# A change to a kernel

A Trainium2 kernel in raw Bass. Each change is traced through the code before it is run; then its result is given, and at the end why.

## The inputs

From the reference program:

~~~python
kernel_name = 'mk_gnn_preln_d2_gnn_r8_b4b69a'
~~~

The reference program's inputs, by name, type and shape:

~~~text
x: float32 [12500, 128]
src: int32 [200000]
dst: int32 [200000]
edge_type_460: int32 [200000]
L0_gnn_Wn_w: float32 [128, 128]
L0_gnn_Wn_b: float32 [128]
L0_gnn_Wg_w: float32 [128, 128]
L0_gnn_Wg_b: float32 [128]
L0_gnn_Wa_w: float32 [128, 128]
L0_gnn_Wa_b: float32 [128]
L1_gnn_emb_rel: float32 [460, 128]
L1_gnn_attn_fc_w: float32 [128, 384]
L1_gnn_attn_fc2_w: float32 [1, 128]
L1_gnn_loop_weight: float32 [128, 128]
~~~

## The kernel

This version passes the check below. Parts that the changes do not touch are left out, as marked.

~~~python
from contextlib import ExitStack
import concourse.bass as bass
from concourse import mybir
F32 = mybir.dt.float32
BF16 = mybir.dt.bfloat16
I32 = mybir.dt.int32
ALU = mybir.AluOpType
ACT = mybir.ActivationFunctionType
AX = mybir.AxisListType.X
P = 128
NODES, D = 12500, 128
EDGES = 200000
RELS = 460
TILES = -(-NODES // P)
NODES_P = TILES * P
PAD_NODE = NODES_P - 1
# ... lines 17 to 21 left out
ALIGN = 2 * P
SEEN = (ITEMS - TILES + 1) * P
PG = 4
PGROUPS = -(-((SEEN + TILES * (ALIGN - 1)) // ALIGN) // PG // 2) * 2
PAIRS = PGROUPS * PG
SURE = SEEN // ALIGN
SPOTS = PAIRS * ALIGN
WIDE = D + 1
# ... lines 30 to 32 left out
GROUPS = TILES // G
# ... lines 34 to 43 left out
def wait(eng, sem, value):
    if isinstance(value, int) and value <= 0:
        return
    eng.wait_ge(sem, value)
def repeat(eng, count, step):
    step(0)
    with eng.Fori(1, count) as i:
        step(i)
class Core:
    def __init__(self, nc, ctx, clears=False):
        self.nc, self.ctx = nc, ctx
        self.cleared = [] if clears else None
        if clears:
            ctx.callback(nc.all_engine_barrier)
            ctx.callback(nc.clear_and_free_semaphores, self.cleared)
    def sb(self, name, shape, dt=F32):
        return self.ctx.enter_context(self.nc.sbuf_tensor(name, shape, dt))
    def ps(self, name, shape, dt=F32):
        return self.ctx.enter_context(self.nc.psum_tensor(name, shape, dt))
    def sem(self, name):
        if self.cleared is not None:
            self.cleared.append(self.nc.alloc_semaphore(name=name))
            return self.cleared[-1]
        return self.ctx.enter_context(self.nc.semaphore(name))
def group(ap, g):
    return ap[g] if isinstance(g, int) else ap[bass.ds(g, 1)].squeeze(0)
def load_numbers(nc, engine, ap, top):
    return nc.values_load_multi_w_load_instructions(
        ap, engines=(engine,), min_val=0, max_val=top,
        skip_runtime_bounds_check_because="the numbers are kept inside their bounds where they are made")[1]
def bc(ap, shape):
    return ap.to_broadcast(shape)
def stage_constants(nc, k):
    with ExitStack() as ctx:
        c = Core(nc, ctx)
        zeroed, made = c.sem("c_zeroed"), c.sem("c_made")
        ramp = c.sb("c_ramp", [P, P], I32)
        part = c.sb("c_part", [P, 1], I32)
# ... lines 82 to 87 stand in the diff
            pool.iota(part[:], [[1, 1]], base=0, channel_multiplier=1).then_inc(zeroed, 1)
            pool.wait_ge(zeroed, 4)
            pool.affine_select(out=k.ident[:], in_=k.ident[:], compare_op=ALU.not_equal, fill=1.0,
                               base=0, pattern=[[-1, P]], channel_multiplier=1).then_inc(made, 1)
            pool.affine_select(out=k.upper[:], in_=k.upper[:], compare_op=ALU.is_gt, fill=0.0,
                               base=0, pattern=[[1, P]], channel_multiplier=-1).then_inc(made, 1)
        @block.vector
        def _(dve):
            dve.memset(k.ones[:], 1.0)
            dve.memset(k.allb[:], 1.0)
            dve.wait_ge(zeroed, 4)
            dve.tensor_copy(k.iota[:], ramp[:])
            dve.tensor_copy(k.iota_p[:], part[:])
            dve.wait_ge(made, 2)
            dve.tensor_copy(k.identb[:], k.ident[:])
def stage_load(nc, k, src, dst, typ):
    with ExitStack() as ctx:
        c = Core(nc, ctx)
        runs, run = EDGES // 1600, 1600
        assert runs * run == EDGES and runs <= P
        flat = c.sb("l_flat", [runs, run], I32)
        follower = c.sb("l_follower", [P, 1], I32)
        falls = c.sb("l_falls", [P, run])
        fell = c.sb("l_fell", [P, 1])
        total = c.ps("l_total", [P, 512])
        ready, loaded, flat_in, fallen, counted = (
            c.sem("l_" + s) for s in ("ready", "loaded", "flat_in", "fallen", "counted"))
        block = ctx.enter_context(nc.Block())
        full = EDGES // (P * P)
        whole = EDGES // P - full * P
        rest = EDGES % P
        @block.sync
        def _(sp):
            sp.dma_start(flat[:], dst.rearrange("(p j) -> p j", j=run)).then_inc(flat_in, 16)
            sp.wait_ge(ready, 4)
            with nc.allow_non_contiguous_dma("124 single numbers"):
                sp.dma_start(follower[0:runs - 1, :], dst.rearrange("(p j) -> p j", j=run)[1:runs, 0:1]).then_inc(flat_in, 16)
            for n, a in enumerate((src, dst, typ)):
# ... lines 126 to 134 left out
        def _(dve):
            for n, pad in enumerate((PAD_NODE, PAD_NODE, 0)):
                dve.memset(k.raw[:, n, full, :], pad).then_inc(ready, 1)
            dve.memset(follower[:], NODES_P).then_inc(ready, 1)
# ... lines 139 to 151 left out
def stage_sort(nc, k):
    with ExitStack() as ctx:
# ... lines 154 to 172 left out
        for turn in range(2):
            with ExitStack() as inner:
                q = Core(nc, inner, clears=True)
                (rows_made, turned, taken, digits, hots, counted, link, ranked, placed, landed, loaded, read,
                 turns) = (q.sem(f"r{turn}_" + s) for s in (
# ... lines 178 to 225 left out
                    pe.wait_ge(rows_made, 1)
                    for m in range(3 * BLOCKS):
                        n, b = divmod(m, BLOCKS)
                        if m >= 2:
                            pe.wait_ge(taken, m - 1)
                        pe.transpose(psT[:, m % 2, 0:P], rowsf[:, n, b, :], k.ident[:]).then_inc(turned, 1)
                    pe.wait_ge(rows_made, 3)
                    def count(i):
                        pe.wait_ge(hots, i + 1)
                        wait(pe, link, i)
                        pe.matmul(psC[:, 0:P], onesb[:], hot[:], start=True, stop=True).then_inc(counted, 1)
                    repeat(pe, ROWS, count)
                    def send(i):
                        pe.wait_ge(hots, ROWS + i + 1)
                        pe.wait_ge(link, ROWS + 2 + SEND_LINKS * i)
                        pe.matmul(psC[:, 0:P], onesb[:], hot[:], start=True, stop=True)
                        pe.matmul(psR[:, 0:P], k.upper[:], hot[:], start=True, stop=True).then_inc(ranked, 1)
                    repeat(pe, ROWS, send)
                @block.scalar
                def _(act):
                    for m in range(3 * BLOCKS):
                        n, b = divmod(m, BLOCKS)
                        act.wait_ge(turned, m + 1)
                        act.copy(record[:, b * P:(b + 1) * P, n], psT[:, m % 2, 0:P]).then_inc(taken, 1)
                @block.gpsimd
                def _(pool):
                    def send(i):
                        pool.wait_ge(placed, i + 1)
                        pool.sem_inc(turns, 1)
                        pool.indirect_dma_start(d, bass.IndirectOffsetOnAxis(place[:, 0:1], 0), sent[:], None
                                                ).then_inc(landed, 16)
                        pool.wait_ge(landed, 16 * (i + 1))
                        pool.sem_inc(read, 1)
                    repeat(pool, ROWS, send)
                @block.sync
                def _(sp):
# ... lines 262 to 268 stand in the diff
        rows = c.sb("e_rows", [P, 3, BLOCKS, P])
        first = c.sb("e_first", [P, BLOCKS], I32)
        turn = c.sb("e_turn", [P, 3, BLOCKS, P])
        item = c.sb("e_item", [P, 2, BLOCKS, P])
        packed = c.sb("e_packed", [P, BLOCKS, P], I32)
        digit = c.sb("e_digit", [P, 2, BLOCKS, P], I32)
        highb = c.sb("e_highb", [P, 2, BLOCKS, P], BF16)
        mask = c.sb("e_mask", [P, BLOCKS, P])
        spare = c.sb("e_spare", [P, P])
        first_tile = c.sb("e_first_tile", [P, BLOCKS])
        below = c.sb("e_below", [P, TILES, BLOCKS])
        below2 = c.sb("e_below2", [P, BLOCKS, TILES])
        count = c.sb("e_count", [P, TILES])
        last = c.sb("e_last", [P, TILES])
        item_no_i = c.sb("e_item_no_i", [P, BLOCKS], I32)
        item_no = c.sb("e_item_no", [P, BLOCKS])
        tile_of = c.sb("e_tile", [P, BLOCKS])
        tile_node = c.sb("e_tile_node", [P, BLOCKS])
        tile_rows = c.sb("e_tile_rows", [BLOCKS, P], I32)
        chunk_of = c.sb("e_chunk_of", [P, BLOCKS], I32)
        totals = c.ps("e_totals", [P, 512])
        turned = c.ps("e_turned", [P, 6, 4, P])
        link, packs, dsts, stored, counts, totalled, tiled, chunked, numbered, gathered = (
            c.sem("e_" + n) for n in ("link", "packs", "dsts", "stored", "counts", "totalled", "tiled", "chunked",
                                      "numbered", "gathered"))
        highs, locals_, lows, srcs, turns, done, copied, kept, tiles_out, tiles_in = (
            c.sem("e_" + n) for n in ("highs", "locals", "lows", "srcs", "turns", "done", "copied", "kept", "tiles_out",
                                      "tiles_in"))
        block = ctx.enter_context(nc.Block())
        @block.sync
        def _(sp):
            sp.wait_ge(packs, 1)
            sp.dma_start(k.src_d.rearrange("(b p) f -> p b f", p=P), rows[:, 0]).then_inc(stored, 16)
            sp.wait_ge(dsts, 1)
            sp.dma_start(k.dst_d.rearrange("(b p) f -> p b f", p=P), rows[:, 1]).then_inc(stored, 16)
            sp.wait_ge(copied, 1)
# ... lines 305 to 314 left out
        def _(pool):
# ... lines 316 to 318 left out
            for b in range(BLOCKS):
                for n, d in enumerate((k.src_d, k.dst_d)):
# ... lines 321 to 324 left out
        def _(dve):
# ... lines 326 to 335 left out
            link_up(dve.tensor_tensor(below[:], bc(first_tile[:].unsqueeze(1), [P, TILES, BLOCKS]),
                                      bc(k.iota[:, 0:TILES].unsqueeze(2), [P, TILES, BLOCKS]), ALU.is_le))
# ... lines 338 to 343 left out
            link_up(dve.tensor_tensor(below2[:], bc(last[:].unsqueeze(1), [P, BLOCKS, TILES]),
                                      bc(item_no[:].unsqueeze(2), [P, BLOCKS, TILES]), ALU.is_le))
# ... lines 346 to 350 left out
            link_up(dve.tensor_scalar(spare[:], k.iota[:], float(NODES_P), None, ALU.add))
            dve.memset(k.place_col[:, ITEMS:], 0)
            dve.wait_ge(gathered, 16 * 2 * BLOCKS)
            link_up(dve.tensor_copy(packed[:], item[:, 0]))
            link_up(dve.tensor_tensor(turn[:, 2], item[:, 1], bc(tile_node[:].unsqueeze(2), [P, BLOCKS, P]),
                                      ALU.subtract))
            link_up(dve.tensor_scalar(digit[:, 0], packed[:], 18, None, ALU.arith_shift_right))
            dve.tensor_copy(highb[:, 0], digit[:, 0]).then_inc(highs, 1)
            dve.tensor_copy(highb[:, 1], turn[:, 2]).then_inc(locals_, 1)
            link_up(dve.tensor_scalar(digit[:, 1], packed[:], PACK - 1, None, ALU.bitwise_and))
            link_up(dve.tensor_copy(item[:, 0], digit[:, 1]))
            link_up(dve.tensor_scalar(mask[:], turn[:, 2], 0.0, None, ALU.is_ge))
            link_up(dve.scalar_tensor_tensor(mask[:], turn[:, 2], float(P), mask[:], ALU.is_lt, ALU.mult))
            wide = bc(spare[:].unsqueeze(1), [P, BLOCKS, P])
            link_up(dve.tensor_tensor(item[:, 0], item[:, 0], wide, ALU.subtract))
            link_up(dve.tensor_tensor(item[:, 0], item[:, 0], mask[:], ALU.mult))
            dve.tensor_tensor(turn[:, 1], item[:, 0], wide, ALU.add).then_inc(srcs, 1)
            link_up(dve.tensor_scalar(packed[:], packed[:], 14, None, ALU.arith_shift_right))
            link_up(dve.tensor_scalar(packed[:], packed[:], LOWS - 1, None, ALU.bitwise_and))
            dve.tensor_copy(turn[:, 0], packed[:]).then_inc(lows, 1)
            dve.wait_ge(done, 8)
            dve.tensor_scalar(k.place_col[:, 0:ITEMS], k.cols[:, 1], float(PAD_NODE), None, ALU.min)
        quads = [(f, b) for f in (2, 1, 0) for b in range(0, BLOCKS, 4)]
        @block.tensor
        def _(pe):
            pe.wait_ge(counts, 1)
            pe.matmul(totals[:, 0:TILES], k.ones[:], count[:], start=True, stop=True).then_inc(totalled, 1)
            pe.wait_ge(tiled, 1)
            pe.transpose(totals[0:BLOCKS, P:2 * P], tile_of[:], k.ident[:]).then_inc(totalled, 1)
            pe.wait_ge(locals_, 1)
            for q, (f, b0) in enumerate(quads):
                if f == 1:
                    pe.wait_ge(srcs, 1)
                if f == 0:
                    pe.wait_ge(lows, 1)
                if q >= 6:
                    pe.wait_ge(done, q - 5)
                for b in range(b0, min(b0 + 4, BLOCKS)):
                    mm = pe.transpose(turned[:, q % 6, b - b0, :], turn[:, f, b, :], k.ident[:])
# ... lines 390 to 395 stand in the diff
                act.wait_ge(turns, q + 1)
                m = min(4, BLOCKS - b0)
                place = k.dst_col if f == 2 else k.cols[:, f]
                act.copy(place[:, b0 * P:(b0 + m) * P], turned[:, q % 6, 0:m, :]).then_inc(done, 1)
def stage_buckets(nc, k):
    with ExitStack() as ctx:
        c = Core(nc, ctx, clears=True)
        number = c.sb("b_number", [P, ITEMS], I32)
        digit = c.sb("b_digit", [P, ITEMS], I32)
        hi = c.sb("b_hi", [P, ITEMS], BF16)
        lo = c.sb("b_lo", [P, ITEMS], BF16)
        M = SRC_HI * LANES
        CALLS = ITEMS // LANES
        marks = {}
        hi_hot = c.sb("b_hi_hot", [P, CALLS, SRC_HI, LANES], BF16)
        lo_hot = c.sb("b_lo_hot", [P, SRC_LO, ITEMS], BF16)
        part = c.sb("b_part", [P, 1], I32)
        part_hi_i = c.sb("b_part_hi_i", [P, 1], I32)
        part_lo_i = c.sb("b_part_lo_i", [P, 1], I32)
        part_hi = c.sb("b_part_hi", [P, 1])
        part_lo = c.sb("b_part_lo", [P, 1])
        same_lane = c.sb("b_same_lane", [P, LANES])
        same_hi = c.sb("b_same_hi", [P, SRC_HI])
        lanes = c.sb("b_lanes", [P, SRC_LO, LANES])
        lane_sum = c.sb("b_lane_sum", [P, SRC_LO])
        spread = c.sb("b_spread", [P, SRC_HI, SRC_LO])
        total = c.sb("b_total", [P, SRC_HI * SRC_LO])
        need_i = c.sb("b_need_i", [P, TILES], I32)
        need = c.sb("b_need", [P, TILES])
        upto = c.sb("b_upto", [P, TILES])
        PB = -(-PAIRS // P)
        pair_no_i = c.sb("b_pair_no_i", [P, PB], I32)
        pair_no = c.sb("b_pair_no", [P, PB])
        passed = c.sb("b_passed", [P, PB, TILES])
        pair_tile = c.sb("b_pair_tile", [P, PB])
        tile_rows = c.sb("b_tile_rows", [PB, P], I32)
# ... lines 432 to 434 left out
        link, hots, counted, summed, turned, copied, numbered, rows_out, rows_in = (
            c.sem("b_" + n) for n in ("link", "hots", "counted", "summed", "turned", "copied", "numbered", "rows_out",
# ... lines 437 to 443 left out
        def _(dve):
# ... lines 445 to 462 left out
            link_up(dve.tensor_scalar(k.skip[:], k.cols[:, 1], float(NODES_P), FAR, ALU.is_ge, ALU.mult))
# ... lines 464 to 473 left out
            link_up(dve.tensor_tensor(lanes[0:M], found, bc(same_lane[0:M].unsqueeze(1), [M, SRC_LO, LANES]), ALU.mult))
            link_up(dve.tensor_reduce(lane_sum[0:M], lanes[0:M], AX, ALU.add))
            link_up(dve.tensor_tensor(spread[0:M], bc(lane_sum[0:M].unsqueeze(1), [M, SRC_HI, SRC_LO]),
                                      bc(same_hi[0:M].unsqueeze(2), [M, SRC_HI, SRC_LO]), ALU.mult))
# ... lines 478 to 480 left out
            link_up(dve.tensor_scalar(need_i[:], total[:, 0:TILES], float(ALIGN - 1), None, ALU.add))
# ... lines 482 to 485 left out
            link_up(dve.tensor_scalar(k.base[:, 0], need[:], float(ALIGN), None, ALU.mult))
            link_up(dve.tensor_tensor(k.fill_at[:], k.base[0:1, 0], total[0:1, 0:TILES], ALU.add))
            link_up(dve.tensor_tensor(passed[:], bc(upto[:].unsqueeze(1), [P, PB, TILES]),
                                      bc(pair_no[:].unsqueeze(2), [P, PB, TILES]), ALU.is_le))
            link_up(dve.tensor_reduce(pair_tile[:], passed[:], AX, ALU.add))
            link_up(dve.tensor_scalar(pair_tile[:], pair_tile[:], float(TILES - 1), None, ALU.min))
            marks["spread"], marks["tile"] = spread_done, n[0]
        @block.tensor
        def _(pe):
            pe.wait_ge(hots, SRC_HI + SRC_LO)
            for j in range(CALLS):
                at = slice(j * LANES, (j + 1) * LANES)
                mm = pe.matmul(ps[0:M, 0:SRC_LO * LANES], hi_hot[:, j].rearrange("p h c -> p (h c)"), lo_hot[:, :, at],
                               start=(j == 0), stop=(j == CALLS - 1))
            mm.then_inc(counted, 1)
            pe.wait_ge(link, marks["spread"])
            pe.matmul(ps_total[:, 0:SRC_HI * SRC_LO], k.ones[0:M], spread[0:M].rearrange("p h v -> p (h v)"),
                      start=True, stop=True).then_inc(summed, 1)
            pe.wait_ge(link, marks["tile"])
            pe.transpose(ps_tile[0:PB, 0:P], pair_tile[:], k.ident[:]).then_inc(turned, 1)
        @block.scalar
        def _(act):
            act.wait_ge(turned, 1)
            act.copy(tile_rows[:], ps_tile[0:PB, 0:P]).then_inc(copied, 1)
        @block.sync
        def _(sp):
            sp.wait_ge(copied, 1)
            sp.dma_start(k.pair_d.rearrange("(b p) -> b p", p=P), tile_rows[:]).then_inc(rows_out, 16)
            sp.wait_ge(rows_out, 16)
            sp.dma_start(k.pair_row[:], k.pair_d.rearrange("(a p) -> a p", a=1)).then_inc(rows_in, 16)
            sp.wait_ge(rows_in, 16)
def stage_nodes0(nc, k, x, w):
    with ExitStack() as ctx:
        c = Core(nc, ctx)
        weights = c.sb("n_weights", [P, 2, D])
        biases = c.sb("n_biases", [P, 3, D])
        sq = c.sb("n_sq", [P, 2, G, D])
        h = c.sb("n_h", [P, 2, G, D])
        hT = c.sb("n_hT", [P, 2, G, P])
        gate_in = c.sb("n_gate_in", [P, 2, G, D])
        pre = c.sb("n_pre", [P, 2, G, D])
# ... lines 527 to 536 stand in the diff
            c.sem("n_" + s) for s in ("link", "centred", "squared", "varied", "rooted", "scaled", "summed"))
        hs, turned, copies, mult, sigs, pres, us = (
            c.sem("n_" + s) for s in ("hs", "turned", "copies", "mult", "sigs", "pres", "us"))
        block = ctx.enter_context(nc.Block())
        prev = k.pre_d.rearrange("(g t p) d -> g p t d", p=P, t=G)
        def rows_of(g):
            return k.u[:, bass.ds(g * G, G), :]
        def of(n, g):
# ... lines 545 to 550 stand in the diff
                    g = 2 * i + s
                    wait(sp, x_in[s], 16 * i)
                    sp.dma_start(rows_of(g), group(xv, g)).then_inc(x_in[s], 16)
# ... lines 554 to 582 stand in the diff
                    g = 2 * i + s
                    pool.wait_ge(hs, g + 1)
                    pool.tensor_copy(rows_of(g), h[:, s]).then_inc(held, 1)
            repeat(pool, GROUPS // 2, hold)
        @block.vector
        def _(dve):
            dve.wait_ge(bias_in, 48)
            dve.tensor_tensor(biases[:, 1], biases[:, 1], biases[:, 2], ALU.add).then_inc(biased, 1)
            def centre(i):
                for s in range(2):
                    g = 2 * i + s
                    dve.wait_ge(x_in[s], 16 * (i + 1))
                    dve.tensor_reduce(of(0, g), rows_of(g), AX, ALU.add).then_inc(link, 1)
                    dve.wait_ge(link, 2 * g + 1)
                    dve.tensor_scalar(of(1, g), of(0, g), -1.0 / D, None, ALU.mult).then_inc(link, 1)
                    dve.wait_ge(link, 2 * g + 2)
                    dve.tensor_tensor(rows_of(g), rows_of(g), bc(of(1, g).unsqueeze(2), [P, G, D]), ALU.add).then_inc(centred, 1)
                    if not (isinstance(g, int) and g == 0):
                        spread(g - 1, 1 - s)
            def spread(g, s):
                dve.wait_ge(squared, g + 1)
                dve.sem_inc(noted, 1)
                dve.tensor_reduce(of(0, g), sq[:, s], AX, ALU.add).then_inc(varied, 1)
            repeat(dve, GROUPS // 2 - 1, centre)
            dve.wait_ge(tail_in, 16)
            centre(GROUPS // 2 - 1)
            spread(GROUPS - 1, 1)
            dve.wait_ge(varied, GROUPS)
            dve.tensor_scalar(sums[:, 1], sums[:, 0], 1.0 / D, EPS, ALU.mult, ALU.add).then_inc(varied, 1)
            dve.wait_ge(rooted, 1)
            dve.reciprocal(sums[:, 0], sums[:, 2]).then_inc(scaled, 1)
            dve.wait_ge(scaled, 1)
            def scale(g, s):
                wait(dve, turned, g - 1)
                wait(dve, held, g - 1)
                dve.scalar_tensor_tensor(h[:, s], rows_of(g), 0.0, bc(of(0, g).unsqueeze(2), [P, G, D]),
# ... lines 619 to 628 left out
            def add_biases(g, s, i):
                dve.wait_ge(mult, g + 1)
                wait(dve, us, g - 1)
                dve.tensor_tensor(gate_in[:, s], psM[:, 0:G, 0, :], bc(biases[:, 0].unsqueeze(1), [P, G, D]), ALU.add).then_inc(summed, 1)
                wait(dve, out[s], 16 * i)
                dve.tensor_tensor(pre[:, s], psM[:, 0:G, 1, :], bc(biases[:, 1].unsqueeze(1), [P, G, D]), ALU.add).then_inc(pres, 1)
            def gated(g, s):
                dve.wait_ge(sigs, g + 1)
                dve.wait_ge(held, g + 1)
                dve.tensor_tensor(rows_of(g), rows_of(g), gate_in[:, s], ALU.mult).then_inc(us, 1)
            dve.wait_ge(biased, 1)
            scale(0, 0)
            repeat(dve, GROUPS // 2 - 1, step)
            step(GROUPS // 2 - 1)
            add_biases(GROUPS - 1, 1, GROUPS // 2 - 1)
            gated(GROUPS - 2, 0)
            gated(GROUPS - 1, 1)
        @block.tensor
        def _(pe):
            pe.wait_ge(wts, 32)
            def turn(g, s):
                pe.wait_ge(hs, g + 1)
                wait(pe, copies, g - 1)
                for t in range(G):
                    mm = pe.transpose(psT[:, s, t, :], h[:, s, t, :], k.ident[:])
                mm.then_inc(turned, 1)
            def product(g, s):
                pe.wait_ge(copies, g + 1)
                wait(pe, pres, g)
                for t in range(G):
                    mm = pe.matmul(psM[:, t], hT[:, s, t, :], weights[:], start=True, stop=True)
                mm.then_inc(mult, 1)
            def step(i):
                for s in range(2):
                    g = 2 * i + s
                    turn(g, s)
                    if not (isinstance(g, int) and g == 0):
                        product(g - 1, 1 - s)
            repeat(pe, GROUPS // 2, step)
# ... lines 668 to 676 stand in the diff
                    act.wait_ge(centred, g + 1)
                    wait(act, varied, g - 1)
                    act.activation(sq[:, s], rows_of(g), ACT.Square).then_inc(squared, 1)
            repeat(act, GROUPS // 2, square)
            act.wait_ge(varied, GROUPS + 1)
            act.activation(sums[:, 2], sums[:, 1], ACT.Sqrt).then_inc(rooted, 1)
            def copy(g, s):
                act.wait_ge(turned, g + 1)
                wait(act, mult, g - 1)
                act.copy(hT[:, s], psT[:, s, 0:G]).then_inc(copies, 1)
            def gate(g, s):
                act.wait_ge(summed, g + 1)
                act.activation(gate_in[:, s], gate_in[:, s], ACT.Sigmoid).then_inc(sigs, 1)
                act.wait_ge(pres, g + 1)
                act.dma_start(group(prev, g), pre[:, s]).then_inc(out[s], 16)
            def step(i):
                copy(2 * i, 0)
                if not isinstance(i, int):
                    gate(2 * i - 1, 1)
                copy(2 * i + 1, 1)
# ... lines 697 to 703 stand in the diff
    with ExitStack() as ctx:
        c = Core(nc, ctx)
        RING = 4
        wide = c.sb("m_wide", [P, 2, W * P], BF16)
        member = c.sb("m_member", [P, 2, W, P])
        BOTH = TILES + LOWS
        hot = c.sb("m_hot", [P, 2, W, BOTH], BF16)
        chosen = c.sb("m_chosen", [P, W, BOTH])
        spot = c.sb("m_spot", [P, W])
        place = c.sb("m_place", [P, RING, W], I32)
        rows = c.sb("m_rows", [P, RING, W, WIDE])
        high = c.sb("m_high", [STACK, 2, W * P], BF16)
        pick = c.sb("m_pick", [STACK, 2, W * P], BF16)
        ps_rows = c.ps("m_ps_rows", [P, 2, W, D])
        ps_both = c.ps("m_ps_both", [P, 2, 512])
        both = ps_both[:, :, 0:W * BOTH].rearrange("p s (w t) -> p s w t", w=W)
        ps_count = c.ps("m_ps_count", [P, 512])
        wide_in = [c.sem("m_wide_in0"), c.sem("m_wide_in1")]
        members, hots, picks, ranked, read, spots, places, types, masked, summed, rowed, counted = (
            c.sem("m_" + s) for s in ("members", "hots", "picks", "ranked", "read", "spots", "places", "types", "masked",
                                      "summed", "rowed", "counted"))
        based = c.sem("m_based")
        landed = [c.sem(f"m_landed{r}") for r in range(RING)]
        turns = c.sem("m_turns")
        block = ctx.enter_context(nc.Block())
        GS = ITEMS // W
        LAST = GS - 1
        STEPS = GS // RING
        assert STEPS * W * RING == ITEMS
        dsts = k.item_dst_d.rearrange("(g t) e -> g (t e)", t=W)
        highs = k.item_high_d.rearrange("(g t) e -> g (t e)", t=W)
        def items(g):
            return bass.ds(g * W, W)
        @block.sync
        def _(sp):
            def step(i):
                for r in range(RING):
# ... lines 741 to 743 left out
                    sp.dma_start(wide[:, s], group(dsts, g).partition_broadcast(P)).then_inc(wide_in[s], 16)
                    sp.dma_start(high[:, s], group(highs, g).partition_broadcast(STACK)).then_inc(wide_in[s], 16)
            repeat(sp, STEPS, step)
        @block.vector
        def _(dve):
            def matrices(g, s, i):
# ... lines 750 to 753 left out
                dve.tensor_tensor(hot[:, s, :, 0:TILES], bc(k.iota[:, 0:TILES].unsqueeze(1), [P, W, TILES]),
                                  bc(k.src_tile[:, items(g)].unsqueeze(2), [P, W, TILES]), ALU.is_equal).then_inc(hots, 1)
                dve.tensor_tensor(hot[:, s, :, TILES:], bc(k.iota[:, 0:LOWS].unsqueeze(1), [P, W, LOWS]),
                                  bc(k.cols[:, 0, items(g)].unsqueeze(2), [P, W, LOWS]), ALU.is_equal).then_inc(hots, 1)
# ... lines 758 to 787 left out
        def _(pe):
# ... lines 789 to 794 left out
            def before(g, s):
                rank = both[:, s, :, 0:TILES]
                pe.matmul(rank, k.ident[:], bc(k.base[:, s].unsqueeze(1), [P, W, TILES]), start=True, stop=False)
                for t in range(W - 1):
                    pe.matmul(rank[:, t + 1:W], k.allb[:], bc(hot[:, s, t, 0:TILES].unsqueeze(1), [P, W - 1 - t, TILES]),
# ... lines 800 to 835 left out
        def _(pool):
            def step(i):
                for r in range(RING):
# ... lines 839 to 842 left out
                    for t in range(W):
                        pool.indirect_dma_start(k.table_d[:], bass.IndirectOffsetOnAxis(place[:, r, t:t + 1], 0),
# ... lines 845 to 849 left out
def stage_sums0(nc, k):
    with ExitStack() as ctx:
        c = Core(nc, ctx, clears=True)
        RING = 4
        rows = c.sb("a_rows", [P, RING, PG, 2 * WIDE])
        pick = c.sb("a_pick", [P, 2, 2 * PG, P])
        ps = c.ps("a_ps", [P, 2, PG, D])
        row_in = [c.sem(f"a_row_in{r}") for r in range(RING)]
        picks, summed, added, emptied = (c.sem("a_" + n) for n in ("picks", "summed", "added", "emptied"))
# ... lines 859 to 861 left out
        tv = k.table_d[0:SPOTS, :].rearrange("(g q p j) d -> g p q (j d)", q=PG, p=P, j=2)
# ... lines 863 to 877 left out
        def _(dve):
            dve.memset(k.rows[:], 0.0).then_inc(emptied, 1)
            def choose(g, r, i):
                dve.wait_ge(row_in[r], 16 * (i + 1))
                wait(dve, summed, PG * (g - 1))
                dve.tensor_tensor(pick[:, r % 2], bc(chunks[:, r, :, D].unsqueeze(2), [P, 2 * PG, P]),
                                  bc(k.iota[:].unsqueeze(1), [P, 2 * PG, P]), ALU.is_equal).then_inc(picks, 1)
# ... lines 885 to 895 left out
            dve.wait_ge(emptied, 1)
# ... lines 897 to 909 left out
def stage_weights1(nc, k, w):
    with ExitStack() as ctx:
# ... lines 912 to 924 left out
        loaded, prods, taken, zeroed = (c.sem("w_" + s) for s in ("loaded", "prods", "taken", "zeroed"))
        block = ctx.enter_context(nc.Block())
        @block.sync
        def _(sp):
# ... lines 929 to 932 left out
            sp.wait_ge(zeroed, 1)
# ... lines 934 to 937 left out
        def _(dve):
            dve.memset(emb[:, RELS // P, :], 0.0).then_inc(zeroed, 1)
# ... lines 940 to 990 left out
def stage_nodes1(nc, k):
    with ExitStack() as ctx:
# ... lines 993 to 1004 left out
        x_in = [c.sem("p_x_in0"), c.sem("p_x_in1")]
        turned, copied, mult, prepared, gates, x1s, link, centred, squared, varied = (
            c.sem("p_" + s) for s in ("turned", "copied", "mult", "prepared", "gates", "x1s", "link", "centred",
                                      "squared", "varied"))
        noted, rooted, hs, turned2, copied2, looped, basics, taken = (
            c.sem("p_" + s) for s in ("noted", "rooted", "hs", "turned2", "copied2", "looped", "basics", "taken"))
        h_out = [c.sem("p_h_out0"), c.sem("p_h_out1")]
        b_out = [c.sem("p_b_out0"), c.sem("p_b_out1")]
        block = ctx.enter_context(nc.Block())
        view = lambda d: d.rearrange("(g t p) d -> g p t d", p=P, t=G)
        xv, prev, hv, bv = view(k.x_d), view(k.pre_d), view(k.h1_d), view(k.basis_d)
        score_out = c.sem("p_score_out")
        PAIRS = GROUPS // 2
# ... lines 1018 to 1021 left out
        def wide(ap):
            return bc(ap.unsqueeze(2), [P, G, D])
        def in_pairs(eng, one, other):
# ... lines 1025 to 1030 left out
            repeat(eng, PAIRS, step)
            other(GROUPS - 1, 1, PAIRS - 1)
        @block.sync
        def _(sp):
            def rows(g, s):
                wait(sp, x1s, g - 1)
                sp.dma_start(pre[:, s], group(prev, g)).then_inc(x_in[s], 16)
                sp.dma_start(xg[:, s], group(xv, g)).then_inc(x_in[s], 16)
# ... lines 1039 to 1041 left out
            repeat(sp, PAIRS, step)
        @block.vector
        def _(dve):
            def prepare(g, s, i):
                dve.wait_ge(x_in[s], 32 * (i + 1))
# ... lines 1047 to 1060 left out
            def spread(g, s):
                dve.wait_ge(squared, g + 1)
                dve.sem_inc(noted, 1)
# ... lines 1064 to 1096 left out
            repeat(dve, PAIRS - 1, step)
            step(PAIRS - 1)
            finish(GROUPS - 1, 1, PAIRS - 1)
        @block.tensor
        def _(pe):
            def turn(g, s, i):
                wait(pe, copied, g)
# ... lines 1104 to 1106 left out
            def product(g, s, i):
                pe.wait_ge(copied, g + 1)
# ... lines 1109 to 1116 left out
            product(GROUPS - 1, (GROUPS - 1) % 2, PAIRS - 1)
# ... lines 1118 to 1132 left out
        def _(act):
            def copy(g, s, i):
                act.wait_ge(turned, g + 1)
                wait(act, mult, g - 1)
                act.copy(aT[:, s], psT[:, 0:G]).then_inc(copied, 1)
# ... lines 1138 to 1156 left out
            def store(g, s, i):
# ... lines 1158 to 1160 left out
                with nc.allow_non_contiguous_dma("a number beside each row"):
                    act.dma_start(group(hv, g)[:, :, D:D + 1], k.node_scores[:, 0, bass.ds(g * G, G)].unsqueeze(2)
                                  ).then_inc(score_out, 16)
            in_pairs(act, copy2, store)
            for s in range(2):
                act.wait_ge(h_out[s], 16 * PAIRS)
                act.wait_ge(b_out[s], 16 * PAIRS)
            act.wait_ge(score_out, 16 * GROUPS)
def stage_attention(nc, k):
    with ExitStack() as ctx:
# ... lines 1171 to 1211 left out
        ones, emptied, tiles_in, hot, turned0, copied0, spread0, link = (
            c.sem("g_" + n) for n in ("ones", "emptied", "tiles_in", "hot", "turned0", "copied0", "spread0", "link"))
        wide_in = [c.sem("g_wide_in0"), c.sem("g_wide_in1")]
        row_in = [c.sem(f"g_row_in{r}") for r in range(RING)]
        places, minds, others, parted, turned, tabled, spread, topped, ran, owned = (
            c.sem("g_" + n) for n in ("places", "minds", "others", "parted", "turned", "tabled", "spread", "topped", "ran",
                                      "owned"))
        expanded, dropped, shrunk, weighed, weights, negated, distances, members, summed, added = (
            c.sem("g_" + n) for n in ("expanded", "dropped", "shrunk", "weighed", "weights", "negated", "distances",
                                      "members", "summed", "added"))
        turns = c.sem("g_turns")
# ... lines 1223 to 1235 left out
        def _(sp):
            sp.dma_start(tile_i[:], k.tile_d.rearrange("(a p) -> a p", a=1).partition_broadcast(P)).then_inc(tiles_in, 16)
            def load(g, r, i):
                wait(sp, minds, g - 1)
                wait(sp, others, g - 1)
                sp.dma_start(wide[:, r % 2], group(dsts, g).partition_broadcast(P)).then_inc(wide_in[r % 2], 16)
# ... lines 1242 to 1254 left out
        def _(dve):
# ... lines 1256 to 1264 left out
            ready(dve.tensor_copy(pick[:], bc(pick_at[:, 0].unsqueeze(2), [3 * S, S, P])))
# ... lines 1266 to 1272 left out
            dve.memset(k.acc[:], 0.0).then_inc(emptied, 1)
# ... lines 1274 to 1282 left out
            dve.wait_ge(emptied, 1)
# ... lines 1284 to 1322 left out
            def weighs(g, r, i):
# ... lines 1324 to 1327 left out
                chain(g, 14, dve.tensor_tensor(score[:], edge[:, s, :, 0:2], bc(edge[:, s, :, 2:3], [P, S, 2]), ALU.add))
                chain(g, 15, dve.scalar_tensor_tensor(score[:], score[:], SLOPE, score[:], ALU.mult, ALU.max))
                wait(dve, weights, g - 1)
# ... lines 1331 to 1413 left out
        def _(act):
# ... lines 1415 to 1434 left out
            def exps(g, r, i):
# ... lines 1436 to 1438 left out
                act.activation(weight[:, s], weigh[:, s], ACT.Exp).then_inc(weights, 1)
                act.wait_ge(weights, g + 1)
# ... lines 1441 to 1470 left out
def stage_out(nc, k, out):
    with ExitStack() as ctx:
# ... lines 1473 to 1477 left out
        b_in = [c.sem("o_b_in0"), c.sem("o_b_in1")]
        r_out = [c.sem("o_r_out0"), c.sem("o_r_out1")]
        dens, means, sums = (c.sem("o_" + s) for s in ("dens", "means", "sums"))
# ... lines 1481 to 1484 left out
        left = NODES - (GROUPS - 1) * G * P
# ... lines 1486 to 1493 left out
        def _(dve):
# ... lines 1495 to 1498 left out
            for g in range(GROUPS):
# ... lines 1500 to 1502 left out
                dve.tensor_tensor(mean[:], k.acc[:, g * G:(g + 1) * G, 1:D + 1],
                                  bc(den[:, 1, g * G:(g + 1) * G].unsqueeze(2), [P, G, D]), ALU.mult).then_inc(means, 1)
                dve.wait_ge(means, g + 1)
                if g >= 2:
                    dve.wait_ge(r_out[g % 2], 16 * (g // 2))
                dve.tensor_tensor(res[:, g % 2], mean[:], basis[:, g % 2], ALU.add).then_inc(sums, 1)
        @block.scalar
        def _(act):
            for g in range(GROUPS - 1):
                act.wait_ge(sums, g + 1)
                act.dma_start(ov[g], res[:, g % 2]).then_inc(r_out[g % 2], 16)
            s = (GROUPS - 1) % 2
            act.wait_ge(sums, GROUPS)
            act.dma_start(tail[0:m * P, :].rearrange("(t p) d -> p t d", p=P), res[:, s, 0:m]).then_inc(r_out[s], 16)
            act.dma_start(tail[m * P:left, :], res[0:left - m * P, s, m]).then_inc(r_out[s], 16)
            act.wait_ge(r_out[0], 16 * 7 + (16 if s == 0 else 0))
            act.wait_ge(r_out[1], 16 * 7 + (16 if s == 1 else 0))
class Kept:
    pass
def build(nc, x, src, dst, typ, w, out):
    k = Kept()
    k.src_d = nc.dram_tensor("src_rows", [ROWS, P], F32).ap()
    k.dst_d = nc.dram_tensor("dst_rows", [ROWS, P], F32).ap()
    k.item_high_d = nc.dram_tensor("item_high", [ITEMS, P], BF16).ap()
    k.item_dst_d = nc.dram_tensor("item_dst", [ITEMS, P], BF16).ap()
    k.tile_d = nc.dram_tensor("item_tiles", [ITEMS], I32).ap()
    k.x_d = nc.dram_tensor("x_rows", [NODES_P, D], F32).ap()
    k.pre_d = nc.dram_tensor("pre_rows", [NODES_P, D], F32).ap()
    k.h1_d = nc.dram_tensor("h1_rows", [NODES_P, D + 1], F32).ap()
    k.basis_d = nc.dram_tensor("basis_rows", [NODES_P, D], F32).ap()
    k.table_d = nc.dram_tensor("message_rows", [SPOTS + ALIGN, WIDE], F32).ap()
    k.pair_d = nc.dram_tensor("pair_tiles", [-(-PAIRS // P) * P], I32).ap()
    with ExitStack() as ctx:
        c = Core(nc, ctx)
        k.ident = c.sb("ident", [P, P])
        k.upper = c.sb("upper", [P, P], BF16)
# ... lines 1539 to 1544 stand in the diff
        k.tile_row = c.sb("tile_row", [1, ITEMS], I32)
        k.place_col = c.sb("place_cols", [P, ITEMS + 2 * S], I32)
        k.z_type = c.sb("z_type", [P, ROWS])
        k.node_scores = c.sb("node_scores", [P, 2, TILES])
        k.type_table = c.sb("type_table", [STACK, LOWS], BF16)
        k.type_row = c.sb("type_row", [STACK, 1])
        k.w1 = c.sb("w1", [P, D + 2])
        k.wg = c.sb("wg", [P, D])
        k.base = c.sb("base", [P, 2, TILES])
        k.fill_at = c.sb("fill_at", [1, TILES], I32)
        k.pair_row = c.sb("pair_row", [1, -(-PAIRS // P) * P], I32)
        stage_constants(nc, k)
        with ExitStack() as inner:
            q = Core(nc, inner)
            k.cols = q.sb("cols", [P, 2, ITEMS])
            with ExitStack() as edges:
                e = Core(nc, edges)
                k.raw = e.sb("raw_edges", [P, 3, BLOCKS, P], I32)
                k.unsorted = e.sb("unsorted", [1, 1], I32)
                stage_load(nc, k, src, dst, typ)
# ... lines 1565 to 1571 stand in the diff
            k.skip = q.sb("skips", [P, ITEMS])
            stage_buckets(nc, k)
            k.u = q.sb("node_rows", [P, TILES, D])
            stage_nodes0(nc, k, x, w)
            stage_messages0(nc, k)
        with ExitStack() as inner:
            k.rows = Core(nc, inner).sb("sum_rows", [P, TILES, D])
            stage_sums0(nc, k)
            stage_nodes1(nc, k)
        k.acc = c.sb("acc", [P, TILES, D + 1])
        stage_attention(nc, k)
        stage_out(nc, k, out)
    return nc
_EDGE = ("src", "dst", "edge_type_460")
def kernel(**inputs):
    import numpy as _np
    import concourse.bacc as _bacc
    from concourse import mybir as _mybir
    from concourse.bass_utils import run_bass_kernel_spmd as _run
    nc = _bacc.Bacc("TRN2", target_bir_lowering=False, num_devices=1)
    arrays, args = {}, {}
    for name in inputs:
        a = _np.ascontiguousarray(inputs[name])
        arrays[f"in_{name}"] = a
        args[name] = nc.dram_tensor(f"in_{name}", a.shape, _mybir.dt.from_np(a.dtype), kind="ExternalInput").ap()
    out = nc.dram_tensor("out_rows", [NODES, D], F32, kind="ExternalOutput").ap()
    build(nc, args["x"], *(args[n] for n in _EDGE), args, out)
    r = _run(nc, [arrays], core_ids=[0])
    return r.results[0]["out_rows"]
~~~

## The check

Each version is built for the chip and then run in the instruction-level simulator with its race detector on. The run must end, and the outputs must be finite and agree with the reference within bounds. A version can fail by a data race, a semaphore race, a deadlock, NaN or inf, wrong values, a read of memory that it has not written, or a refusal by the build. The simulator fills memory that was never written with NaN and refuses most reads of bytes that still belong to an earlier tile. The race detector takes semaphore waits and drains, with what follows from them, as order. Queue order serves between TensorE's matmuls and transposes, except in the row-tile case below; on another engine it does not order a compute instruction's write after an earlier compute instruction's read, whatever the distance. It also counts as data races, when nothing orders them, two engines on one PSUM bank and 32-partition quadrant, reads included; two matmuls from different row tiles of one tiling mode into one bank and quadrant; and two Pool instructions in which different Q7 cores both read or both write the same 16 partitions, the cores being counted from each operand's start partition. A wait on an engine's compute instruction covers its earlier compute instructions. Most reads of SBUF or PSUM bytes last written under another tensor's name are refused, padding included.

## Change 1, to the kernel above

~~~diff
--- before.py
+++ after.py
@@ -82,6 +82,7 @@
         block = ctx.enter_context(nc.Block())
         @block.gpsimd
         def _(pool):
+            pool.memset(k.zero[:], 0.0).then_inc(k.zeroed, 1)
             pool.memset(k.ident[:], 0.0).then_inc(zeroed, 1)
             pool.memset(k.upper[:], 1.0).then_inc(zeroed, 1)
             pool.iota(ramp[:], [[1, P]], base=0, channel_multiplier=0).then_inc(zeroed, 1)
@@ -262,7 +263,7 @@
                     sp.wait_ge(read, ROWS)
                     sp.dma_start(again[:], d.rearrange("(b p f) w -> p b (f w)", p=P, f=P)).then_inc(loaded, 16)
                     sp.wait_ge(loaded, 16)
-def stage_edges(nc, k):
+def stage_edges(nc, k, x):
     with ExitStack() as ctx:
         c = Core(nc, ctx, clears=True)
         raw = k.raw
@@ -390,6 +391,11 @@
                 mm.then_inc(turns, 1)
         @block.scalar
         def _(act):
+            act.wait_ge(k.zeroed, 1)
+            act.dma_start(k.table_d[SURE * ALIGN:(PAIRS + 1) * ALIGN, :].rearrange("(t p j) d -> p t (j d)", p=P, j=2),
+                          bc(k.zero[:].unsqueeze(1), [P, PAIRS + 1 - SURE, 2 * WIDE])).then_inc(k.emptied, 16)
+            act.dma_start(k.x_d[NODES:NODES_P, :], k.zero[0:NODES_P - NODES, 0:D]).then_inc(k.x_copied, 16)
+            act.dma_start(k.x_d[0:NODES, :], x).then_inc(k.x_copied, 16)
             act.wait_ge(totalled, 2)
             act.copy(tile_rows[:], totals[0:BLOCKS, P:2 * P]).then_inc(copied, 1)
             for q, (f, b0) in enumerate(quads):
@@ -527,10 +533,9 @@
         sums = c.sb("n_sums", [P, 3, TILES])
         psT = c.ps("n_psT", [P, 2, 8, P])
         psM = c.ps("n_psM", [P, 8, 2, D])
-        zero = c.sb("n_zero", [P, 2 * WIDE])
         filled = c.sem("n_filled")
-        held, noted, copied, wts, zeroed, tables, tail_in, bias_in, biased = (
-            c.sem("n_" + s) for s in ("held", "noted", "copied", "wts", "zeroed", "tables", "tail_in", "bias_in", "biased"))
+        held, noted, wts, zeroed, tail_in, bias_in, biased = (
+            c.sem("n_" + s) for s in ("held", "noted", "wts", "zeroed", "tail_in", "bias_in", "biased"))
         out = [c.sem("n_out0"), c.sem("n_out1")]
         x_in = [c.sem("n_x_in0"), c.sem("n_x_in1")]
         link, centred, squared, varied, rooted, scaled, summed = (
@@ -545,6 +550,10 @@
             return sums[:, n, bass.ds(g * G, G)]
         @block.sync
         def _(sp):
+            for n, name in enumerate(("L0_gnn_Wa_w", "L0_gnn_Wn_w")):
+                sp.dma_start(weights[:, n, :], w[name]).then_inc(wts, 16)
+            for n, name in enumerate(("L0_gnn_Wa_b", "L0_gnn_Wn_b", "L0_gnn_Wg_b")):
+                sp.dma_start(biases[:, n, :], w[name].partition_broadcast(P)).then_inc(bias_in, 16)
             xv = x[0:(GROUPS - 1) * G * P, :].rearrange("(g t p) d -> g p t d", p=P, t=G)
             def step(i):
                 for s in range(2):
@@ -554,29 +563,22 @@
             repeat(sp, GROUPS // 2 - 1, step)
             g = GROUPS - 2
             sp.dma_start(rows_of(g), xv[g]).then_inc(x_in[0], 16)
-            sp.wait_ge(zeroed, 2)
+            sp.wait_ge(zeroed, 1)
             at = (GROUPS - 1) * G * P
             whole = (NODES - at) // P
             sp.dma_start(k.u[:, (GROUPS - 1) * G:(GROUPS - 1) * G + whole, :],
                          x[at:at + whole * P, :].rearrange("(t p) d -> p t d", p=P)).then_inc(x_in[1], 16)
             sp.dma_start(k.u[0:NODES - at - whole * P, TILES - 1, :], x[at + whole * P:NODES, :]).then_inc(tail_in, 16)
-            for n, name in enumerate(("L0_gnn_Wa_w", "L0_gnn_Wn_w")):
-                sp.dma_start(weights[:, n, :], w[name]).then_inc(wts, 16)
-            for n, name in enumerate(("L0_gnn_Wa_b", "L0_gnn_Wn_b", "L0_gnn_Wg_b")):
-                sp.dma_start(biases[:, n, :], w[name].partition_broadcast(P)).then_inc(bias_in, 16)
-            sp.wait_ge(tables, 16)
+            sp.wait_ge(k.emptied, 16)
             for a in range(0, TILES, 14):
                 ends = load_numbers(nc, mybir.EngineType.SP, k.fill_at[0:1, a:a + 14], SPOTS)
                 for end in ends:
                     sp.dma_start(k.table_d[bass.ds(end, ALIGN), :].rearrange("(p j) d -> p (j d)", j=2),
-                                 zero[:, 0:2 * WIDE]).then_inc(filled, 16)
-            sp.dma_start(k.x_d[0:NODES, :], x).then_inc(copied, 16)
-            sp.dma_start(k.x_d[NODES:NODES_P, :], zero[0:NODES_P - NODES, 0:D]).then_inc(copied, 16)
-            sp.wait_ge(copied, 32)
+                                 k.zero[:, 0:2 * WIDE]).then_inc(filled, 16)
+            sp.wait_ge(k.x_copied, 32)
             sp.wait_ge(filled, 16 * TILES)
         @block.gpsimd
         def _(pool):
-            pool.memset(zero[:], 0.0).then_inc(zeroed, 1)
             pool.memset(k.u[:, TILES - 1, :], 0.0).then_inc(zeroed, 1)
             def hold(i):
                 for s in range(2):
@@ -668,9 +670,6 @@
             product(GROUPS - 1, 1)
         @block.scalar
         def _(act):
-            act.wait_ge(zeroed, 1)
-            act.dma_start(k.table_d[SURE * ALIGN:(PAIRS + 1) * ALIGN, :].rearrange("(t p j) d -> p t (j d)", p=P, j=2),
-                          bc(zero[:].unsqueeze(1), [P, PAIRS + 1 - SURE, 2 * WIDE])).then_inc(tables, 16)
             def square(i):
                 for s in range(2):
                     g = 2 * i + s
@@ -697,7 +696,6 @@
                 gate(2 * i, 0)
             repeat(act, GROUPS // 2, step)
             gate(GROUPS - 1, 1)
-            act.wait_ge(tables, 16)
             for s in range(2):
                 act.wait_ge(out[s], 16 * (GROUPS // 2))
 def stage_messages0(nc, k):
@@ -1539,6 +1537,8 @@
         k.allb = c.sb("allb", [P, P], BF16)
         k.ones = c.sb("ones", [P, P])
         k.identb = c.sb("identb", [P, P], BF16)
+        k.zero = c.sb("zero", [P, 2 * WIDE])
+        k.zeroed, k.emptied, k.x_copied = (c.sem(n) for n in ("zeroed", "emptied", "x_copied"))
         k.iota = c.sb("iota", [P, P])
         k.iota_p = c.sb("iota_p", [P, 1])
         k.dst_col = c.sb("dst_cols", [P, ITEMS])
@@ -1565,7 +1565,7 @@
                 unsorted = nc.values_load(k.unsorted[:], min_val=0, max_val=1)
                 with nc.If(unsorted > 0):
                     stage_sort(nc, k)
-                stage_edges(nc, k)
+                stage_edges(nc, k, x)
             stage_weights1(nc, k, w)
             k.src_tile = q.sb("src_tiles", [P, ITEMS])
             k.src_low = q.sb("src_lows", [P, ITEMS])
~~~

### Trace

1. The diff, in order:
- `stage_constants`: Pool gains `memset(k.zero)`, which increments the new `k.zeroed`.
- `stage_edges` takes `x`. Its ScalarE block gains a wait and three DMAs: the zeros into `k.table_d` (`k.emptied`), the 44 tail rows of `k.x_d`, and the copy of `x` (both `k.x_copied`).
- `stage_nodes0` loses `n_zero`, `n_copied` and `n_tables`. The loads of `weights` and `biases` move to the head of the SP stream. SP waits for `zeroed` 1 instead of 2, then `k.emptied` 16 and `k.x_copied` 32. Pool loses its memset of `zero`. ScalarE loses its table DMA and both waits.
- `build` adds `k.zero` [128, 258] F32 and three outer semaphores, and passes `x`.

2. Does the new Pool memset disturb the count in `stage_constants`? `zeroed` there is met by ident, upper, ramp and part, which makes 4. The new memset increments only `k.zeroed`. `pool.wait_ge(zeroed, 4)` and VectorE's wait for 4 therefore keep their meaning. `k.zero` and `k.zeroed` are created before `stage_constants(nc, k)` is called. The memset is an SBUF write over 128 partitions, which is legal on Pool. Its neighbour writes `k.ident`, a different tensor.

3. Who writes `k.zero` before it is read? ScalarE runs `act.wait_ge(k.zeroed, 1)` ahead of its DMAs. There is one increment in the whole kernel and it is never cleared by the printed code. `stage_edges` uses `clears=True`, but `self.cleared` holds only what that Core's `sem` allocated, that is the `e_` names. `k.zeroed`, `k.emptied` and `k.x_copied` belong to the outer Core `c`, made without clears. The clears of `stage_sort` and `stage_buckets` likewise name their own lists. A clear cannot meet the DMA increments that may still be outstanding at those points.

4. Shapes of the table DMA. The destination covers rows SURE*256 to (PAIRS+1)*256. With j=2 and p=128 each t is 256 rows, so t = PAIRS+1-SURE and the last dimension is 2*129 = 258. The source is `k.zero[:].unsqueeze(1)` broadcast to [128, PAIRS+1-SURE, 258]. They agree. The table has SPOTS + ALIGN = (PAIRS+1)*256 rows, so the end is inside. The source repeats elements, which the Trainium skill's DMA page allows; the destination names each once. The tail is NODES_P - NODES = 98*128 - 12500 = 44 rows from 44 partitions, 128 of 258 columns. The copy of `x` is 12500 by 128 on both sides and ends where the tail starts, so the two need no mutual order. F32 to F32 means no cast, so the ScalarE queue may issue them.

5. Descriptor count for the copy of `x`: taken row by row, the slowest dimension would be 12500, whose largest divisor up to 16 is 10. Even a descriptor per row gives 1250 per engine, far below the 65,535 limit of the DMA page. The table transfer has 128 partitions on 16 engines, 8*t runs each. With PAIRS near 900, t is of the order of a hundred or two, also small.

6. Can the ScalarE additions stall `stage_edges`? After the wait, already satisfied from the constants stage, ScalarE issues and moves to `act.wait_ge(totalled, 2)`. No wait in this stage depends on the new transfers. The compute order on `tile_rows` and `turned` is unchanged.

7. These transfers outlive their stage. Could something touch their bytes before they land? The source `k.zero` is allocated in the outer context until the end of `build`, so no later stage reuses it. `k.raw`, freed after `stage_edges`, is not an operand. In DRAM, `k.table_d` is next written in printed code by the fills in `stage_nodes0` and then by the indirect scatter of `stage_messages0`; `k.x_d` is next read in `stage_nodes1`. `stage_buckets` uses `k.pair_d`. The insides of `stage_weights1` are left out, though its arguments are weights and it has nothing visible on these two. The `d` of `stage_sort` is defined in omitted lines; the printed end waits for `loaded`, so even scratch traffic there is finished by SP before the stage closes.

8. Fills against the emptying, both writes to `k.table_d`. SP has `sp.wait_ge(k.emptied, 16)` before `load_numbers` and the 98 fills. Exactly one DMA posts 16 to `k.emptied`, so 16 means landed. This orders write after write although the issuing engines differ. The fills' source `k.zero` was written before the emptying was issued, so the same chain covers SP's read.

9. The x rows: two DMAs share `k.x_copied`, total 32, and the only wait is for 32. Partial increments of one cannot stand in for the other at the full total. SP waits there inside `stage_nodes0`, and SP itself issues the `xv` loads in `stage_nodes1`, so the read is ordered. The removal of ScalarE's `act.wait_ge(tables, 16)` at the stage end leaves SP's wait for `k.emptied`, plus `filled` at 16*TILES. Is that enough for the Pool scatter in the next stage? The block of `stage_nodes0` ends after SP's waits, and the fills written by SP relied on the same stage boundary to reach Pool. Whether the boundary is a barrier is not printed as such; the order of `filled` against Pool needs it equally, so the removed ScalarE wait adds no separate requirement.

10. The counts in `stage_nodes0`. `zeroed` now receives one increment, from `pool.memset(k.u[:, TILES - 1, :], 0.0)`. SP waits for 1, which now means just that memset, before loading the tail rows of the last tile. With the old memset gone, 1 cannot be met by another instruction. ScalarE's old `wait_ge(zeroed, 1)` is gone with its DMA. The names `tables` and `copied` have no remaining printed use there; `copies` is another semaphore. Omitted lines 619 to 628 lie in VectorE's scale and step, where nothing printed calls for them.

11. Early weight loads. `weights` receives two DMAs, 32, and PE waits `wts` 32; `biases` receives three, 48, and VectorE waits 48. Neither buffer has another earlier writer in this stage. Could a previous tensor at the same addresses still be in use? `stage_buckets` ends its SP stream with `rows_in` 16 and has an explicit `all_engine_barrier` on exit, so its SBUF use is over. The new outstanding DMAs touch only `k.zero`. On the SP queue the loads precede the x loop and depend on nothing; `x_in[s]` values stay per-slot.

12. First trip of the SP loop: i=0, s=0, g=0, x_in[0] reaches 16, and VectorE waits 16*(0+1). Last: g = GROUPS-2 posts the next 16 on x_in[0], and the tail posts x_in[1] and `tail_in`. None of these values changes. SP can now block on `k.emptied`, but that was issued several stages earlier, behind only the wait for `k.zeroed`, already satisfied, so there is no cycle.

13. Space: `k.zero` costs 1032 bytes per partition for the whole kernel, while `n_zero` of the same size leaves `stage_nodes0`. That stage does not grow; others grow by about 1 KiB. The attention stage's buffers are left out, so its total cannot be formed. Semaphores: three outer ones added, two removed in `stage_nodes0`, a small growth.

14. Weighing: no printed access loses its order. The riskiest new access is the emptying of `k.table_d` left in flight across several stages, closed by `sp.wait_ge(k.emptied, 16)` ahead of the fills. The residual risk is unseen space in a later stage. The forecast is that the version passes.

Verdict before the run: it passes the check (chance of passing: 88 in 100).

### Result

The version failed with a semaphore race.

~~~text
SemaphoreRace: DVE (I-11430) waits for semaphore $124 n_x_in0 >= 96, which can be met by SP (I-1599) (incremented it to 96) and also by SP (I-1618) (incremented it to 112): on hardware the wait may pass after either.
~~~

## Trying a fix

The message says that VectorE's wait for `n_x_in0` >= 96 may be met by the SP load that brings it to 96 or by the one that brings it to 112. GROUPS is 14, so SP's loop makes six loads per slot, each behind `wait(sp, x_in[s], 16 * i)`. The seventh on slot 0, `rows_of(g), xv[g]`, has no such wait and can add its parts to the sixth's. Formerly the bias loads stood behind these loads, so `dve.wait_ge(bias_in, 48)` likely held VectorE until all had landed; moving them to the head let `centre` start early. A repair must put each seventh increment after the sixth. SP waits for 96 before it, as its loop does. The slot 1 load into `k.u` has the same slip and gets the same wait; the early loads stay.

~~~diff
--- before.py
+++ after.py
@@ -563,8 +563,10 @@
             repeat(sp, GROUPS // 2 - 1, step)
             g = GROUPS - 2
+            sp.wait_ge(x_in[0], 16 * (GROUPS // 2 - 1))
             sp.dma_start(rows_of(g), xv[g]).then_inc(x_in[0], 16)
             sp.wait_ge(zeroed, 1)
             at = (GROUPS - 1) * G * P
             whole = (NODES - at) // P
+            sp.wait_ge(x_in[1], 16 * (GROUPS // 2 - 1))
             sp.dma_start(k.u[:, (GROUPS - 1) * G:(GROUPS - 1) * G + whole, :],
                          x[at:at + whole * P, :].rearrange("(t p) d -> p t d", p=P)).then_inc(x_in[1], 16)
~~~

Both seventh loads are now issued only after 96 has fully arrived on their semaphore, so neither can meet a wait for 96. SP's new waits rest only on its own six loads per slot, so they form no cycle, and every total stays 112. No space or semaphore is added. The remaining risk is a second fault that this one hid, in the early-running stage or in the transfers left in flight across stages; that seems the smaller part. Chance of passing: 87 in 100.

The patched version passed the check.

The run confirms that the message is gone and that no other fault shows; the patched version was not run on a chip. The patch cures the fault: SP now waits for the sixth load's full count before each slot's last load, and the early loads stay. No run tested the slot 1 wait alone. "each behind `wait(sp, x_in[s], 16 * i)`" is false for trip 0, where `wait` returns at once. "A repair must put each seventh increment after the sixth" is too strong: a semaphore of its own for each seventh load, with VectorE waiting on it, would also meet the rule. "GROUPS is 14" rests on left-out lines, though stage_out's `16 * 7` agrees.

## Why change 1 failed

The deciding rule is in the message and on the Trainium skill's DMA page: two DMAs in flight on one semaphore can fill each other's count. The unguarded loads stood in the passing kernel, likely shielded in the checker by the bias wait. A chip could reduce group 10 before it landed. That page also says completion is in general not FIFO per issuing engine; whether the old order held on a chip was not run.

The trace in hindsight. Step 12 stopped short. "None of these values changes" is true, but what orders the increments does change. It ran trip 0 and the last load and did not ask whether the load before the last had been waited for. Step 14's "no printed access loses its order" is the false step. Step 11 had closed the moved loads with "`x_in[s]` values stay per-slot", which says nothing about two loads in flight on one slot.

Step 9 applied the partial-increment argument to `k.x_copied` and never to `x_in`. The old position of the bias loads was also not traced, although `dve.wait_ge(bias_in, 48)` opens the VectorE stream. Setting `wait(sp, x_in[s], 16 * i)`, which stops at 80 on the loop's last trip, beside the unguarded `xv[g]` load would have shown the gap that the patched version closes on both slots.

The trace named no second fault, and the run of the patched version showed none.

To carry over. When DMA loads that another engine waits on first are moved ahead of a loop, check which later waits they were ordering, and check that a peeled last load on a slot's semaphore waits for the previous load's full count, is ordered after the other engine's wait for that count, or has a semaphore of its own.
